# Running all eight batches in one unrolled block, without the outer hardware loop and the surplus preparation at its end

A Trainium2 kernel in raw Bass, reviewed for correctness before it was run.

## The reference

~~~python
import numpy as np
import jax
import jax.numpy as jnp
def _softmax(x, axis=-1):
    return jax.nn.softmax(x, axis=axis)
def _gelu(x):
    return jax.nn.gelu(x, approximate=True)
def _silu(x):
    return jax.nn.silu(x)
def _sigmoid(x):
    return jax.nn.sigmoid(x)
def _layernorm(x, axis=-1, eps=1e-05):
    m = jnp.mean(x, axis=axis, keepdims=True)
    v = jnp.var(x, axis=axis, keepdims=True)
    return (x - m) / jnp.sqrt(v + eps)
def _scatter_add(tgt, idx, src, axis=0):
    return tgt.at[idx].add(src)
def _segment_sum(src, seg, n):
    return jax.ops.segment_sum(src, seg, n)
kernel_name = 'mk_prb_d1_jaxref_r8_603534'
def setup_inputs(seed: int=0):
    np.random.seed(seed)
    _w = jnp.asarray
    def _L0_attn_setup():
        import jax, jax.numpy as jnp
        import numpy as np
        N_HEAD = 16
        MIN_CTX = 32
        FULL_CTX = 128
        def _pruning_ratio(T):
            if T < MIN_CTX:
                return 1.0
            if T >= FULL_CTX:
                return 0.2
            progress = (T - MIN_CTX) / (FULL_CTX - MIN_CTX)
            return 0.5 - 0.3 * progress
        key = jax.random.key(seed)
        ks = jax.random.split(key, 3)
        B, T, C = (2, 256, 128)
        x = jax.random.normal(ks[0], (B, T, C), jnp.float32)
        w_attn = jax.random.normal(ks[1], (3 * C, C), jnp.float32) * 0.02
        b_attn = jnp.zeros((3 * C,), jnp.float32)
        w_proj = jax.random.normal(ks[2], (C, C), jnp.float32) * 0.02
        b_proj = jnp.zeros((C,), jnp.float32)
        return {'x': x, 'w_attn': w_attn, 'b_attn': b_attn, 'w_proj': w_proj, 'b_proj': b_proj}
    _L0_attn_in = _L0_attn_setup()
    def _L0_ffn_setup():
        import jax, jax.numpy as jnp
        import numpy as np
        B, S, D_MODEL, D_FF, E, R, TOP_K = (4, 256, 128, 512, 8, 16, 2)
        key = jax.random.key(seed)
        ks = jax.random.split(key, 9)
        sd = 1.0 / np.sqrt(D_MODEL)
        return {'hidden_states': jax.random.normal(ks[0], (B, S, D_MODEL), jnp.float32), 'wi': jax.random.normal(ks[1], (D_FF, D_MODEL), jnp.float32) * sd, 'bi': jax.random.normal(ks[2], (D_FF,), jnp.float32) * 0.01, 'wo': jax.random.normal(ks[3], (D_MODEL, D_FF), jnp.float32) * (1.0 / np.sqrt(D_FF)), 'bo': jax.random.normal(ks[4], (D_MODEL,), jnp.float32) * 0.01, 'lora_A': jax.random.normal(ks[5], (E, R, D_MODEL), jnp.float32) * sd, 'lora_B': jax.random.normal(ks[6], (E, D_FF, R), jnp.float32) * 0.02, 'gate_w': jax.random.normal(ks[7], (E, D_MODEL), jnp.float32) * sd, 'gate_b': jax.random.normal(ks[8], (E,), jnp.float32) * 0.01}
    _L0_ffn_in = _L0_ffn_setup()
    _d = {'L0_attn_x': _L0_attn_in['x'], 'L0_attn_w_attn': _L0_attn_in['w_attn'], 'L0_attn_b_attn': _L0_attn_in['b_attn'], 'L0_attn_w_proj': _L0_attn_in['w_proj'], 'L0_attn_b_proj': _L0_attn_in['b_proj'], 'L0_ffn_wi': _L0_ffn_in['wi'], 'L0_ffn_bi': _L0_ffn_in['bi'], 'L0_ffn_wo': _L0_ffn_in['wo'], 'L0_ffn_bo': _L0_ffn_in['bo'], 'L0_ffn_lora_A': _L0_ffn_in['lora_A'], 'L0_ffn_lora_B': _L0_ffn_in['lora_B'], 'L0_ffn_gate_w': _L0_ffn_in['gate_w'], 'L0_ffn_gate_b': _L0_ffn_in['gate_b']}
    _x0 = _d['L0_attn_x']
    _d['L0_attn_x'] = jax.random.normal(jax.random.fold_in(jax.random.key(seed), 1), (8, 512, 128), dtype=_x0.dtype)
    del _x0
    return _d
def reference(L0_attn_x, L0_attn_w_attn, L0_attn_b_attn, L0_attn_w_proj, L0_attn_b_proj, L0_ffn_wi, L0_ffn_bi, L0_ffn_wo, L0_ffn_bo, L0_ffn_lora_A, L0_ffn_lora_B, L0_ffn_gate_w, L0_ffn_gate_b):
    def _L0_attn_ref(x, w_attn, b_attn, w_proj, b_proj):
        import jax, jax.numpy as jnp
        import numpy as np
        N_HEAD = 16
        MIN_CTX = 32
        FULL_CTX = 128
        def _pruning_ratio(T):
            if T < MIN_CTX:
                return 1.0
            if T >= FULL_CTX:
                return 0.2
            progress = (T - MIN_CTX) / (FULL_CTX - MIN_CTX)
            return 0.5 - 0.3 * progress
        B, T, C = x.shape
        nh = N_HEAD
        hd = C // nh
        neg_inf = jnp.float32(-jnp.inf)
        qkv = x @ w_attn.T + b_attn
        q, k, v = jnp.split(qkv, 3, axis=2)
        to_heads = lambda t: t.reshape(B, T, nh, hd).transpose(0, 2, 1, 3)
        q, k, v = (to_heads(q), to_heads(k), to_heads(v))
        att = jnp.einsum('bhid,bhjd->bhij', q, k) / jnp.sqrt(jnp.float32(hd))
        i = jnp.arange(T)
        causal = i[None, :] <= i[:, None]
        att = jnp.where(causal[None, None], att, neg_inf)
        S = jax.nn.relu(att[:, 0])
        S = S.at[..., 0].set(0.0)
        S = S * (1.0 - jnp.eye(T, dtype=S.dtype))
        S_shifted = jnp.concatenate([jnp.zeros((B, 1, T), S.dtype), S[:, :-1]], axis=1)
        FF = jnp.cumsum(S_shifted, axis=1)
        att = att - FF[:, None]
        ratio = _pruning_ratio(T)
        memory_budget = max(1, int(T * ratio))
        if ratio < 1.0:
            FF_mod = jnp.where(causal[None], FF, jnp.inf)
            sorted_idx = jnp.argsort(FF_mod, axis=-1)
            rank = jnp.argsort(sorted_idx, axis=-1)
            eff_k = jnp.minimum(memory_budget - 1, i + 1)
            keep = rank < eff_k[None, :, None]
            keep = keep | jnp.eye(T, dtype=bool)[None]
            att = jnp.where(keep[:, None], att, neg_inf)
        y = jax.nn.softmax(att, axis=-1) @ v
        y = y.transpose(0, 2, 1, 3).reshape(B, T, C)
        return y @ w_proj.T + b_proj
    def _L0_ffn_ref(hidden_states, wi, bi, wo, bo, lora_A, lora_B, gate_w, gate_b):
        import jax, jax.numpy as jnp
        import numpy as np
        B, S, D_MODEL, D_FF, E, R, TOP_K = (4, 256, 128, 512, 8, 16, 2)
        logits = jnp.einsum('bsd,ed->bse', hidden_states, gate_w) + gate_b
        scores = jax.nn.softmax(logits, axis=-1)
        top_v, top_i = jax.lax.top_k(scores, TOP_K)
        val_sum = top_v.sum(axis=-1)
        out = jnp.zeros_like(hidden_states)
        for e in range(E):
            count = (top_i == e).sum(axis=-1).astype(hidden_states.dtype)
            gate = count * val_sum
            inter = jnp.einsum('bsd,fd->bsf', hidden_states, wi) + bi + jnp.einsum('bsr,fr->bsf', jnp.einsum('bsd,rd->bsr', hidden_states, lora_A[e]), lora_B[e])
            h = jax.nn.relu(inter)
            expert_out = jnp.einsum('bsf,df->bsd', h, wo) + bo
            out = out + gate[..., None] * expert_out
        return out
    x = L0_attn_x
    xn = _layernorm(x, axis=-1)
    x = x + _L0_attn_ref(xn, L0_attn_w_attn, L0_attn_b_attn, L0_attn_w_proj, L0_attn_b_proj) + _L0_ffn_ref(xn, L0_ffn_wi, L0_ffn_bi, L0_ffn_wo, L0_ffn_bo, L0_ffn_lora_A, L0_ffn_lora_B, L0_ffn_gate_w, L0_ffn_gate_b)
    return x
_drawn_inputs = setup_inputs
def setup_inputs(seed=0):
    import zlib
    import numpy as np
    out = dict(_drawn_inputs(seed))
    spreads = {'L0_attn_b_attn': (0.0, 0.531), 'L0_attn_b_proj': (0.0, 0.1)}
    factors = {'L0_attn_w_attn': 8.0,
     'L0_attn_w_proj': 3.586,
     'L0_ffn_bi': 8.0,
     'L0_ffn_bo': 6.371,
     'L0_ffn_gate_b': 23.412}
    for name, (base, spread) in spreads.items():
        noise = np.random.default_rng([zlib.crc32(name.encode()), seed]).standard_normal(out[name].shape)
        drawn = base * np.exp(spread * noise) if base else spread * noise
        out[name] = jnp.asarray(drawn.astype(out[name].dtype))
    for name, factor in factors.items():
        out[name] = (out[name] * factor).astype(out[name].dtype)
    return out
~~~

## The kernel before

This version passed the check below.

Parts that the change does not touch are left out, as marked.

~~~python
from contextlib import ExitStack
import concourse.bass as bass
from concourse import mybir
F32 = mybir.dt.float32
BF16 = mybir.dt.bfloat16
ALU = mybir.AluOpType
ACT = mybir.ActivationFunctionType
AX = mybir.AxisListType.X
P = 128
B, T, C = 8, 512, 128
XN = 4
STEPS = 4
NH, HD = 16, 8
NA = T // P
HALF = ((0, 1), (2, 3))
FF, NE, R = 512, 8, 16
NF = FF // P
KEEP = max(1, int(T * 0.2)) - 1
SCALE = 1.0 / HD ** 0.5
EPS = 1e-5
BIG = 1.0e30
MARK = -3.0e38
FAST = 2
SLACK = 8 * FAST
HALVINGS = 8
REACH = 1.25
AIM = KEEP - SLACK / 2 + 0.5
PADS = SLACK
ROUNDS = -(-KEEP // 8)
WIDE = PADS + T
VW = HD + 1
OW = 512 // NH
Q_PART = (0, 0, 1, 1, 0, 2)
K_PART = (0, 1, 0, 1, 2, 0)
ROWS = 96
UNITS = [(a, h, 4 // w) for a, w in ((0, 1), (1, 2), (2, 4), (3, 4)) for h in range(0, NH, 4 // w)]
NU = len(UNITS)
LAST = [max(u for u in range(NU) if UNITS[u][0] == a) for a in range(NA)]
HEADS_TO = [sum(x[2] for x in UNITS[:u + 1]) for u in range(NU)]
OFF = [P * a * (a + 1) // 2 for a in range(NA + 1)]
FOFF = [sum(T - P * x for x in range(c)) for c in range(NA + 1)]
NS_RING, NT_RING, NM_RING = 3, 2, 2
NA_RING, NP_RING = 6, 6
LAG_T, LAG_P = 3, 4
OUT_LAG, OT_LAG, YT_LAG = 1, 2, 4
TAIL = 13
QUAD = 4
GROUPS = NH // QUAD
GROUP_OF = [GROUPS * a + h // QUAD for a, h, g in UNITS]
ENDS_GROUP = [u + 1 == NU or GROUP_OF[u + 1] != GROUP_OF[u] for u in range(NU)]
PLACE_OF = {(a, h + j): (u, (a + 1) * j) for u, (a, h, g) in enumerate(UNITS) for j in range(g)}
NG = NA * GROUPS
HIDDEN_AT = (14, 17, 20, 23)
FFN_JOBS = [("z", 1, "act"), ("mask0", 3, "dve"), ("mask1", 4, "dve")] + \
    [(f"h{f}{j}", HIDDEN_AT[f] + j, "act") for f in range(NF) for j in range(2)] + \
    [("down0", 28, "dve"), ("down1", 30, "dve")]
ATT_JOBS = [(f"ot{a}", LAST[a] + LAG_P + OT_LAG, "dve") for a in range(NA)] + \
    [(f"yt{a}", LAST[a] + LAG_P + YT_LAG, "act") for a in range(NA)] + \
    [("proj0", 40, "dve"), ("proj1", LAST[3] + LAG_P + YT_LAG + 2, "dve")]
PREP_AT = {
# ... lines 61 to 71 left out
    "top1_narrow": (39, 37), "top1_wide": (39, 38), "replace1_narrow": (39, 39), "replace1_wide": (39, 40),
    "flag": (40, 41),
    "mask_0": (40, 42), "mask_1": (40, 45), "mask_2": (40, 48), "mask_3": (40, 50),
}
SECOND_AT = {
    "moments": 23, "root": 23, "norm": 24, "xt": 26, "q": 27, "k": 29, "gate": 30, "route": 31, "choices": 32,
    "share": 34, "rest_q": 28, "second_q": 29, "third_q": 30, "rest_k": 30, "second_k": 31, "third_k": 32,
}
PREP_JOBS = [("xt", "act"), ("q", "act"), ("k", "act"), ("gate", "dve"), ("v", "dve")] + \
    [(f"s{c}", "act") for c in range(NA)] + [(f"f{a}", "dve") for a in range(NA)] + [("flag", "dve")]
EARLY = ("moments", "root", "norm", "xt", "q", "k", "rest_q", "second_q", "third_q", "rest_k", "second_k", "third_k",
         "gate", "route", "choices", "share")
NW = 14
SETUP_JOBS = [("w_attn", 0), ("small", 7), ("rows", 7), ("w_in", 12), ("w_out", 12), ("lora_b", 12)]
class Plan:
    def __init__(self, steps, preps, setup):
        self.setup = setup
        self.late = range(preps)
        self.early = range(0 if setup else 1, preps + 1)
        jobs = [(o, (name, 0), "act") for name, o in SETUP_JOBS] if setup else []
        for k in range(steps):
            jobs += [(NU * k + o, (name, k), who) for name, o, who in FFN_JOBS + ATT_JOBS]
        jobs += [(self.slot(name, n), (name, n), who) for name, who in PREP_JOBS
                 for n in (self.early if name in EARLY else self.late)]
        jobs.sort(key=lambda x: x[0])
        self.at, self.number, self.place, self.reads, self.last = {}, {}, {}, {}, []
        counts = {"act": 0, "dve": 0}
        for i, (t, key, who) in enumerate(jobs):
            self.at.setdefault(t, []).append(key)
            self.number[key] = i
            if key[0][0] == "h" and key[0][2] == "1":
                self.place[key] = self.place[key[0][:2] + "0", key[1]]
                self.last[self.place[key]] = key
            else:
                self.place[key] = len(self.last)
                self.last.append(key)
            counts[who] += 1
            self.reads[key] = (who, counts[who])
    def slot(self, name, n):
        if n not in (self.early if name in EARLY else self.late):
            return None
        if self.setup:
            return PREP_AT[name][0] if n == 0 else SECOND_AT[name]
        return PREP_AT[name][1] + NU * n
def build(nc, x, w_attn, b_attn, w_proj, b_proj, wi, bi, wo, bo, lora_a, lora_b, gate_w, gate_b, out):
    ctx = ExitStack()
    with ctx:
        def sb(name, shape, dt=F32):
            return ctx.enter_context(nc.sbuf_tensor(name, shape, dt))
        def sem(name):
            return ctx.enter_context(nc.semaphore(name))
# ... lines 123 to 219 left out
        def bank(name):
            return ctx.enter_context(nc.psum_tensor(name, [P, 512], F32))
# ... lines 222 to 225 left out
        names = ["w_in", "x_in", "const", "w_prep", "scored", "masked", "shifted", "turned", "weighed",
                 "summed", "taken", "m_full", "act_read", "dve_read", "varred", "rooted", "xn_done",
                 "limited", "ruled", "centred", "split", "stacked", "less_done", "exp_done",
                 "hot_wide", "scanned", "nf_done", "halved", "counted", "rested", "parted", "again",
                 "selected", "mask_done", "h_sum", "stored", "dve_chain", "pool_chain",
                 "act_chain", "sel", "zeroed", "zeroed_1", "w_first", "w_rows"]
        s = {n: sem(n) for n in names}
        w_in, x_in, const, w_prep = s["w_in"], s["x_in"], s["const"], s["w_prep"]
        scored, masked, shifted, turned = s["scored"], s["masked"], s["shifted"], s["turned"]
        weighed, summed, taken = s["weighed"], s["summed"], s["taken"]
        m_full, act_read, dve_read = s["m_full"], s["act_read"], s["dve_read"]
        varred, rooted, xn_done, split, stacked = s["varred"], s["rooted"], s["xn_done"], s["split"], s["stacked"]
        less_done, exp_done, hot_wide = s["less_done"], s["exp_done"], s["hot_wide"]
        scanned, nf_done, selected, mask_done = s["scanned"], s["nf_done"], s["selected"], s["mask_done"]
        h_sum, stored = s["h_sum"], s["stored"]
        dve_chain, pool_chain, act_chain, sel = s["dve_chain"], s["pool_chain"], s["act_chain"], s["sel"]
        zeroed, halved, counted, rested, parted = s["zeroed"], s["halved"], s["counted"], s["rested"], s["parted"]
        zeroed_1, w_first, w_rows = s["zeroed_1"], s["w_first"], s["w_rows"]
        again, limited, ruled, centred = s["again"], s["limited"], s["ruled"], s["centred"]
        x_d = x.rearrange("b (a p) c -> b p a c", p=P)
        out_d = out.rearrange("b (a p) c -> b p a c", p=P)
        def run_block(i, steps, preps, setup=False):
            plan = Plan(steps, preps, setup)
            into = (lambda n: n % 2) if setup else (lambda n: (n + 1) % 2)
            x_into = (lambda n: n % XN) if setup else (lambda n: (n + 1) % XN)
            at = plan.slot
            nth = (lambda n: n) if setup else (lambda n: n - 1)
            end = NU * max(steps, 1) + TAIL
            def full(name, k):
                return plan.number[name, k] + 1
            def wait_full(eng, name, k):
                eng.wait_ge(m_full, full(name, k))
            def wait_read(eng, name, k):
                who, n = plan.reads[name, k]
                eng.wait_ge(act_read if who == "act" else dve_read, n)
            def groups_to(u):
                return NG * (u // NU) + GROUP_OF[u % NU] + 1
            def m_bank(name, k):
                return ps_m[plan.place[name, k] % NM_RING]
            with nc.Block() as block:
                def store(sp, k, part):
                    wait_read(sp, ("proj0", "proj1")[part], k)
                    lo, hi = ((0, NA - 1), (NA - 1, NA))[part]
                    b = i * STEPS + k
                    sp.dma_start(out_d[bass.ds(b, 1), :, lo:hi, :].rearrange("o p a c -> p (o a) c"),
                                 res[:, lo:hi, :]).then_inc(stored, 16)
                @block.sync
                def _(sp):
                    if setup:
                        sp.dma_start(xs[:, 0, :, :], x_d[0]).then_inc(x_in, 16)
                        sp.dma_start(raw_attn, w_attn.rearrange("(t p) c -> p t c", p=P)).then_inc(w_first, 16)
                        sp.dma_start(raw_bqk[:, :], b_attn[0:2 * P].rearrange("(t p) -> t p", p=P)).then_inc(w_first, 16)
                        sp.dma_start(raw_wi, wi.rearrange("(f p) c -> p f c", p=P)).then_inc(w_in, 16)
                        sp.dma_start(raw_wo, wo).then_inc(w_in, 16)
                        for f in range(NF):
                            sp.dma_start(raw_b[:, f], lora_b[:, P * f:P * f + P, :].rearrange("e p r -> p e r"))\
                                .then_inc(w_in, 16)
                        sp.dma_start(raw_a, lora_a.rearrange("e r c -> (e r) c")).then_inc(w_in, 16)
                        sp.dma_start(raw_wp, w_proj).then_inc(w_in, 16)
                        sp.dma_start(raw_gate[:, :], gate_w).then_inc(w_in, 16)
                        sp.dma_start(raw_bi[:, :], bi.rearrange("(f p) -> f p", p=P)).then_inc(w_in, 16)
                        sp.dma_start(bias_row[:, 0:P], b_attn[2 * P:3 * P].rearrange("(o p) -> o p", o=1))\
                            .then_inc(w_in, 16)
                        sp.dma_start(bias_row[:, P:P + NE], gate_b.rearrange("(o p) -> o p", o=1)).then_inc(w_in, 16)
                        sp.dma_start(bias2[:, 0, :], b_proj.rearrange("(o p) -> o p", o=1)).then_inc(w_in, 16)
                        sp.dma_start(bias2[:, 1, :], bo.rearrange("(o p) -> o p", o=1)).then_inc(w_in, 16)
                    def fetch(n):
                        if nth(n) >= 1:
                            sp.wait_ge(x_in, 16 * nth(n))
                        if n >= XN - 1:
                            wait_read(sp, "down1", n - (XN - 1))
                        if setup:
                            b = n
                        elif n + 1 < STEPS:
                            b = i * STEPS + (n + 1)
                        else:
                            b = (n + 1 - STEPS) + (B - STEPS) - i * (B - STEPS)
                        sp.dma_start(xs[:, x_into(n), :, :],
                                     x_d[bass.ds(b, 1)].rearrange("o p a c -> p (o a) c")).then_inc(x_in, 16)
                    def make_stacks(n):
                        if not setup:
                            sp.wait_ge(scored, NU * n)
                        for t in range(2):
                            if setup:
                                sp.wait_ge((zeroed, zeroed_1)[n], 2)
                            sp.wait_ge(split, 2 * nth(n) + t + 1)
                            stack, part = ((qs, Q_PART), (ks, K_PART))[t]
                            for j in range(len(part)):
                                sp.dma_start(stack[8 * j:8 * j + 8, into(n), :, :], parts[:, t, part[j], :])\
                                    .then_inc(stacked, 16)
                    fetch(1)
                    if setup:
                        make_stacks(0)
                        sp.wait_ge(w_prep, 3)
                        for j in range(2):
                            sp.dma_start(bias_rows[0:3, j, :, :], bias_part[:, j, :, :, :]).then_inc(w_rows, 16)
                        sp.wait_ge(w_rows, 32)
                    for k in range(steps):
                        if k >= 1:
                            make_stacks(k)
                            store(sp, k - 1, 1)
                        if k + 2 <= preps:
                            fetch(k + 2)
                        store(sp, k, 0)
                    make_stacks(preps)
                    if steps:
                        store(sp, steps - 1, 1)
                        sp.wait_ge(stored, 32 * steps)
                    sp.wait_ge(stacked, 192 * len(plan.early))
                @block.gpsimd
                def _(pool):
                    chain = [0]
                    def link(ins):
                        chain[0] += 1
                        ins.then_inc(pool_chain, 1)
                        pool.wait_ge(pool_chain, chain[0])
                    if setup:
                        link(nc.gpsimd.memset(ident[:, :], 0.0))
                        nc.gpsimd.affine_select(out=ident[:, :], in_=ident[:, :], compare_op=ALU.not_equal, fill=1.0,
                                                base=0, pattern=[[-1, P]], channel_multiplier=1).then_inc(const, 1)
                        link(nc.gpsimd.memset(minus_half[:, :], -0.5))
                        link(nc.gpsimd.memset(half_mark[:, :], -MARK / 2))
                        link(nc.gpsimd.memset(not_first[:, :], 1.0))
# ... lines 349 to 357 left out
                        link(nc.gpsimd.iota(query[:, :], pattern=[[P, NA]], base=1, channel_multiplier=1,
                                            allow_small_or_imprecise_dtypes=True))
                        link(nc.gpsimd.iota(pad_no[:, :, :], pattern=[[0, NA], [1, PADS]], base=0, channel_multiplier=0,
                                            allow_small_or_imprecise_dtypes=True))
                        nc.gpsimd.memset(va[:, :, :, :], 1.0).then_inc(const, 1)
                    def pool_prepares(n, t):
                        if setup and n == 0 and t == at("third_k", 0) + 1:
                            for stack in (qs, ks):
                                nc.gpsimd.memset(stack[:, 1].rearrange("p h t -> p (h t)").bitcast(F32), 0.0)\
                                    .then_inc(zeroed_1, 1)
                        if t == at("root", n):
                            pool.wait_ge(varred, nth(n) + 1)
                            if setup:
                                pool.wait_ge(pool_chain, chain[0])
                            nc.gpsimd.tensor_tensor(rstd[:, :], var[:, :], minus_half[:, :], ALU.pow).then_inc(rooted, 1)
                            pool.wait_ge(rooted, nth(n) + 1)
                            nc.gpsimd.tensor_tensor(shift[:, :], minus_mean[:, :], rstd[:, :], ALU.mult).then_inc(centred, 1)
                        for j in range(2):
                            if t == at(("rest_q", "rest_k")[j], n):
                                wait_read(pool, ("q", "k")[j], n)
                                if n >= 1 and not setup:
                                    wait_full(pool, f"h{NF - 1}1", n - 1)
                                nc.gpsimd.tensor_tensor(rest[:, j, :], qk32[:, j, :], parts[:, j, 0, :], ALU.subtract)\
                                    .then_inc(rested, 1)
                            if t == at(("third_q", "third_k")[j], n):
                                pool.wait_ge(parted, 2 * nth(n) + j + 1)
                                nc.gpsimd.tensor_tensor(parts[:, j, 2, :], rest[:, j, :], parts[:, j, 1, :],
                                                        ALU.subtract).then_inc(split, 1)
                        for a in range(NA):
                            if t == at(f"s{a}", n):
# ... lines 388 to 399 left out
                            link(nc.gpsimd.affine_select(out=edge, in_=edge, compare_op=ALU.not_equal, fill=0.0,
                                                         base=0, pattern=[[-1, P]], channel_multiplier=1))
                            if not setup:
                                pool.wait_ge(masked, NH * NA * n)
                            nc.gpsimd.tensor_tensor(mask[:, into(n), OFF[a]:OFF[a + 1]], nf[:, OFF[a]:OFF[a + 1]],
                                                    work[:, a, PADS:PADS + P * (a + 1)], ALU.subtract)\
                                .then_inc(mask_done, 1)
                    for t in range(end):
                        k, o = divmod(t, NU)
                        if k < steps:
                            a, h0, g = UNITS[o]
                            w = P * (a + 1)
                            for j in range(g):
                                col = ar[:, t % NA_RING, w * j:w * j + w]
                                pool.wait_ge(masked, NH * NA * k + HEADS_TO[o] - g + j + 1)
                                nc.gpsimd.tensor_scalar(col, col, -1.0, mx[:, t % NA_RING, j:j + 1], ALU.mult, ALU.add)\
                                    .then_inc(shifted, 1)
                        for n in range(preps + 1):
                            pool_prepares(n, t)
                        if k < steps:
                            for f in range(NF):
                                if o == dict((n, q) for n, q, _ in FFN_JOBS)[f"h{f}1"] + 1:
# ... lines 422 to 427 left out
                def _(act):
                    chain = [0]
                    def link(ins):
                        chain[0] += 1
                        ins.then_inc(act_chain, 1)
                    def copy(dst, src, name, k, last=True, **kw):
                        ins = nc.scalar.activation(dst, src, ACT.Identity, **kw)
                        ins.then_inc(act_read if last else act_chain, 1)
                    def weights(name):
                        m = m_bank(name, 0)
                        if name == "w_attn":
                            copy(wq[:, :].rearrange("c (d h) -> c d h", d=HD),
                                 m[:, 0:128].rearrange("c (h d) -> c d h", d=HD), name, 0, False)
                            copy(wk[:, :].rearrange("c (d h) -> c d h", d=HD),
                                 m[:, 128:256].rearrange("c (h d) -> c d h", d=HD), name, 0, False)
                            copy(wv[:, :], m[:, 256:384], name, 0, False)
                            copy(bqk_col[:, 0:1], m[:, 384:385], name, 0, False, scale=SCALE)
                            copy(bqk_col[:, 1:2], m[:, 385:386], name, 0)
                        elif name == "w_in":
# ... lines 447 to 451 left out
                        elif name == "small":
                            copy(a_t[:, :], m[:, 0:128], name, 0, False)
                            copy(wp_t[:, :], m[:, 128:256], name, 0, False)
                            copy(gate_t[:, :], m[:, 256:264], name, 0, False)
                            copy(bi_col[:, :], m[:, 264:268], name, 0)
                        elif name == "rows":
                            copy(bias_b[:, :], m[:, 0:P + NE], name, 0)
                    def act_prepares(n, t):
# ... lines 460 to 466 left out
                        if t == at("choices", n):
                            act.wait_ge(less_done, nth(n) + 1)
                            nc.scalar.activation(expd[:, :, :], less[:, :, :], ACT.Exp).then_inc(exp_done, 1)
                            if n >= 1 and not setup:
                                wait_full(act, "mask1", n - 1)
                            for j in range(2):
# ... lines 473 to 480 left out
                        for a in range(NA):
                            if t == at(f"mask_{a}", n):
                                act.wait_ge(selected, n + 1)
                                data = work[:, a, PADS:PADS + P * (a + 1)]
                                nc.scalar.activation(data, data, ACT.Relu, bias=half_mark[:, :])\
                                    .then_inc(limited, 1)
                        r, odd = divmod(t - at("search", n), 2) if n in plan.late else (-1, 0)
                        if 0 <= r < HALVINGS and not odd:
                            act.wait_ge(halved, (HALVINGS + 1) * n + r + 1)
# ... lines 490 to 495 left out
                    for t in range(end):
                        k, o = divmod(t, NU)
                        for name, n in plan.at.get(t, []):
                            if plan.reads[name, n][0] != "act":
                                continue
                            wait_full(act, name, n)
# ... lines 502 to 504 left out
                            elif name == "xt":
                                if n >= 1 and not setup:
                                    wait_full(act, f"h{NF - 1}1", n - 1)
                                copy(xnt[:, into(n), :], m[:, :], name, n)
                            elif name in ("q", "k"):
                                j = ("q", "k").index(name)
                                if nth(n) >= 1:
                                    act.wait_ge(split, 2 * nth(n))
                                    act.wait_ge(stacked, 192 * nth(n))
                                if setup:
                                    wait_read(act, "w_attn", 0)
                                copy(qk32[:, j, :], m[:, :], name, n, False, bias=bqk_col[:, j:j + 1],
                                     scale=(SCALE, 1.0)[j])
                                copy(parts[:, j, 0, :], m[:, :], name, n, bias=bqk_col[:, j:j + 1],
                                     scale=(SCALE, 1.0)[j])
                            elif name[0] == "s":
                                j = int(name[1])
                                if n >= 1:
                                    act.wait_ge(scanned, NA * (n - 1) + j + 1)
                                if setup:
                                    act.wait_ge(const, 2)
                                w = T - P * j
                                nc.scalar.activation(s0[:, FOFF[j]:FOFF[j] + w], m[:, 0:w], ACT.Relu,
                                                     scale=not_first[:, min(j, 1):min(j, 1) + 1]).then_inc(act_read, 1)
                            elif name == "z":
                                if n >= 1:
# ... lines 531 to 543 left out
                        u = t - LAG_T
                        if 0 <= u < NU * steps:
                            a, h0, g = UNITS[u % NU]
                            act.wait_ge(turned, u + 1)
# ... lines 548 to 550 left out
                            nc.scalar.activation(pr[:, u % NP_RING, 0:w], ps_t[u % NT_RING][:, 0:w], ACT.Exp, scale=-1.0)\
                                .then_inc(weighed, 1)
                        for kk in range(steps):
                            for a in range(NA):
                                if t == NU * kk + LAST[a] + LAG_P + OUT_LAG:
# ... lines 556 to 562 left out
                def _(pe):
                    def fill(name, n):
                        i_place = plan.place[name, n]
                        if i_place >= NM_RING:
                            wait_read(pe, *plan.last[i_place - NM_RING])
                        m = m_bank(name, n)
                        c = into(n)
# ... lines 570 to 723 left out
                def _(dve):
# ... lines 725 to 729 left out
                    def constants():
# ... lines 731 to 748 left out
                        link(nc.vector.reciprocal(reach[:, :], query[:, :]))
                        link(nc.vector.tensor_scalar(reach[:, :], reach[:, :], REACH * KEEP, 1.0, ALU.mult, ALU.min))
                        link(nc.vector.tensor_scalar(all_low[:, :], query[:, :], KEEP + 0.5, None, ALU.is_lt))
                        for a in range(NA):
                            w = P * (a + 1)
                            link(nc.vector.memset(few[:, a:a + 1], float(w - AIM if a < 2 else w - 2 * AIM)))
                    def moments(n):
                        c = into(n)
# ... lines 757 to 779 left out
                    def route(n):
                        wait_full(dve, "gate", n)
                        if setup:
                            wait_read(dve, "rows", 0)
                        if nth(n) >= 1:
                            dve.wait_ge(hot_wide, 2 * nth(n))
                        m = m_bank("gate", n)
                        nc.vector.tensor_tensor(
                            logit[:, :, :], m[:, 0:NA * NE].rearrange("p (a e) -> p a e", e=NE),
                            bias_b[:, P:P + NE].rearrange("p (o e) -> p o e", o=1).to_broadcast([P, NA, NE]), ALU.add)\
                            .then_inc(dve_read, 1)
                        dve.wait_ge(dve_read, plan.reads["gate", n][1])
                        link(choose(0))
                    def route_second(n):
# ... lines 794 to 817 left out
                    def search_start(n):
                        dve.wait_ge(dve_read, plan.reads[f"f{NA - 1}", n][1])
                        link(nc.vector.tensor_tensor(step_to[:, :], greatest[:, :], reach[:, :], ALU.mult))
                        for r in range(HALVINGS):
# ... lines 822 to 885 left out
                    def rounds_from_scratch(n):
                        wait_full(dve, "flag", n)
                        nc.vector.tensor_reduce(flag[:, :], m_bank("flag", n)[0:1, 0:NA], AX, ALU.add).then_inc(dve_read, 1)
                        dve.wait_ge(dve_read, plan.reads["flag", n][1])
                        dve.wait_ge(dve_chain, chain[0])
                        link(nc.vector.tensor_copy(flag_i[:, :], flag[:, :]))
                        failed = dve.value_load(flag_i[0:1, 0:1])
                        with dve.If(failed > 0):
                            dve.sem_clear(again)
                            nc.vector.memset(work[:, :, 0:PADS], MARK).then_inc(again, 1)
# ... lines 896 to 900 left out
                            dve.wait_ge(again, 2 + NA)
                            with dve.Fori(0, ROUNDS):
                                dve.sem_clear(again)
                                for a in range(NA):
# ... lines 905 to 910 left out
                        nc.vector.memset(flag[:, :], 0.0).then_inc(selected, 1)
                    if setup:
                        dve.wait_ge(w_first, 32)
                        nc.vector.tensor_copy(bqk_dh[:, :].rearrange("t (d h) -> t d h", d=HD),
                                              raw_bqk[:, :].rearrange("t (h d) -> t d h", d=HD)).then_inc(w_prep, 1)
                    for t in range(end):
                        k, o = divmod(t, NU)
                        for name, n in plan.at.get(t, []):
                            if plan.reads[name, n][0] != "dve":
                                continue
                            m = m_bank(name, n)
                            if name == "v":
                                wait_full(dve, name, n)
                                if setup:
                                    wait_read(dve, "rows", 0)
                                    dve.wait_ge(const, 2)
# ... lines 927 to 934 left out
                            elif name == "gate":
                                route(n)
                            elif name == "flag":
                                rounds_from_scratch(n)
                            elif name[0] == "f":
                                a = int(name[1])
                                wait_full(dve, name, n)
                                if n >= 1 and a == 0:
                                    dve.wait_ge(mask_done, NA * n)
                                nc.vector.tensor_scalar(nf[:, OFF[a]:OFF[a + 1]], m[:, 0:P * (a + 1)], -1.0, None,
                                                        ALU.mult, ALU.min, accum_out=greatest[:, a:a + 1])\
                                    .then_inc(dve_read, 1)
                            elif name[0:4] == "mask":
                                j = int(name[4])
                                wait_full(dve, name, n)
                                wait_read(dve, "z", n)
                                if n >= 1:
                                    wait_full(dve, f"h{NF - 1}1", n - 1)
                                    dve.wait_ge(split, 2 * n)
                                nc.vector.tensor_tensor(zm[:, j, :], m[:, :], z[:, :], ALU.mult).then_inc(dve_read, 1)
                            elif name[0:4] == "down":
                                wait_full(dve, name, n)
                                for a in HALF[int(name[4])]:
                                    ins = nc.vector.scalar_tensor_tensor(
                                        out=down[:, a, :], in0=m[:, P * a:P * a + P], scalar=vsum[:, n % 2, a:a + 1],
                                        in1=xs[:, n % XN, a, :], op0=ALU.mult, op1=ALU.add)
                                ins.then_inc(dve_read, 1)
                            elif name[0:2] == "ot":
                                a = int(name[2])
                                wait_full(dve, name, n)
                                if n >= 1:
                                    wait_full(dve, f"yt{a}", n - 1)
                                o3 = m[:, :].rearrange("p (h d) -> p h d", d=OW)
                                link(nc.vector.reciprocal(rec[:, :].rearrange("p (h o) -> p h o", o=1),
                                                          o3[:, :, HD:VW]))
                                nc.vector.tensor_tensor(
                                    y[:, a, :, :], o3[:, :, 0:HD],
                                    rec[:, :].rearrange("p (h o) -> p h o", o=1).to_broadcast([P, NH, HD]), ALU.mult)\
                                    .then_inc(dve_read, 1)
                            elif name[0:4] == "proj":
# ... lines 975 to 979 left out
                                nc.vector.tensor_tensor(res[:, lo:hi, :].rearrange("p a c -> p (a c)"),
                                                        m[:, 0:P * (hi - lo)],
                                                        down[:, lo:hi, :].rearrange("p a c -> p (a c)"), ALU.add)\
                                    .then_inc(dve_read, 1)
                        if k < steps:
                            a, h0, g = UNITS[o]
                            w = P * (a + 1)
# ... lines 987 to 991 left out
                            for j in range(g):
                                nc.vector.tensor_tensor_reduce(
                                    out=ar[:, t % NA_RING, w * j:w * j + w], in0=ps_s[t % NS_RING][:, w * j:w * j + w],
                                    in1=mask[:, k % 2, OFF[a]:OFF[a + 1]], scale=1.0, scalar=MARK, op0=ALU.add, op1=ALU.max,
                                    accum_out=mx[:, t % NA_RING, j:j + 1]).then_inc(masked, 1)
                        for n in range(preps + 1):
                            if t == at("moments", n):
                                moments(n)
                                if setup and n == 0:
                                    constants()
                            if t == at("route", n):
# ... lines 1003 to 1005 left out
                            for c in range(NA):
                                if t == at(f"scan{c}", n):
                                    forget(n, c)
                            if n not in plan.late:
                                continue
                            if t == at("search", n) - 1:
                                search_start(n)
                            r, odd = divmod(t - at("search", n), 2)
                            if 0 <= r < HALVINGS:
                                (search_step if odd else search_count)(n, r)
                            for width, tiles in (("narrow", (0, 1, 2)), ("wide", (3,))):
                                if t == at(f"under_{width}", n):
                                    under_threshold(n, tiles)
                            if t == at("reach", n):
                                in_reach()
                            for width, tiles in (("narrow", (0, 1, 2)), ("wide", (3,))):
                                if t == at(f"marks_{width}", n):
                                    marks(tiles)
                            for r in range(FAST):
                                for width, tiles in (("narrow", (0, 1)), ("wide", (2, 3))):
                                    if t == at(f"top{r}_{width}", n):
                                        eight_largest(tiles)
                                for width, tiles in (("narrow", (0, 1, 2)), ("wide", (3,))):
                                    if t == at(f"replace{r}_{width}", n):
                                        replace_largest(tiles)
            with nc.Block() as clear:
                @clear.sync
                def _(sp):
                    for one in s.values():
                        sp.sem_clear(one)
        run_block(0, 0, 1, setup=True)
        with nc.Fori(0, B // STEPS) as i:
            run_block(i, STEPS, STEPS)
_INS = ['L0_attn_x', 'L0_attn_w_attn', 'L0_attn_b_attn', 'L0_attn_w_proj', 'L0_attn_b_proj', 'L0_ffn_wi', 'L0_ffn_bi',
        'L0_ffn_wo', 'L0_ffn_bo', 'L0_ffn_lora_A', 'L0_ffn_lora_B', 'L0_ffn_gate_w', 'L0_ffn_gate_b']
def kernel(**inputs):
    import numpy as _np
    import concourse.bacc as _bacc
    from concourse import mybir as _mybir
    from concourse.bass_utils import run_bass_kernel_spmd as _run
    nc = _bacc.Bacc("TRN2", target_bir_lowering=False, num_devices=1)
    arrays, args = {}, []
    for name in _INS:
        a = _np.ascontiguousarray(inputs[name])
        arrays[f"in_{name}"] = a
        args.append(nc.dram_tensor(f"in_{name}", a.shape, _mybir.dt.from_np(a.dtype), kind="ExternalInput").ap())
    out = nc.dram_tensor("out", (8, 512, 128), _mybir.dt.float32, kind="ExternalOutput").ap()
    build(nc, *args, out)
    r = _run(nc, [arrays], core_ids=[0])
    return r.results[0]["out"]
~~~

## The change

The main block used to hold four steps and run twice in a hardware loop, each pass preparing the next pass's batches and so doing useless preparation at the very end. The change unrolls all eight batches into one block after the setup block, which removes the loop's back edge and one clearing of the semaphores. Preparation now stops at the last real batch: seven late preparations and six early ones follow what setup already did. Batch numbers become plain integers, and the fetches, stack copies and one wait are trimmed to the new counts.

~~~diff
--- before.py
+++ after.py
@@ -8,9 +8,9 @@
 AX = mybir.AxisListType.X
 P = 128
 B, T, C = 8, 512, 128
 XN = 4
-STEPS = 4
+STEPS = B
 NH, HD = 16, 8
 NA = T // P
 HALF = ((0, 1), (2, 3))
 FF, NE, R = 512, 8, 16
@@ -86,9 +86,9 @@
 class Plan:
     def __init__(self, steps, preps, setup):
         self.setup = setup
         self.late = range(preps)
-        self.early = range(0 if setup else 1, preps + 1)
+        self.early = range(0, preps + 1) if setup else range(1, preps)
         jobs = [(o, (name, 0), "act") for name, o in SETUP_JOBS] if setup else []
         for k in range(steps):
             jobs += [(NU * k + o, (name, k), who) for name, o, who in FFN_JOBS + ATT_JOBS]
         jobs += [(self.slot(name, n), (name, n), who) for name, who in PREP_JOBS
@@ -243,9 +243,9 @@
         zeroed_1, w_first, w_rows = s["zeroed_1"], s["w_first"], s["w_rows"]
         again, limited, ruled, centred = s["again"], s["limited"], s["ruled"], s["centred"]
         x_d = x.rearrange("b (a p) c -> b p a c", p=P)
         out_d = out.rearrange("b (a p) c -> b p a c", p=P)
-        def run_block(i, steps, preps, setup=False):
+        def run_block(steps, preps, setup=False):
             plan = Plan(steps, preps, setup)
             into = (lambda n: n % 2) if setup else (lambda n: (n + 1) % 2)
             x_into = (lambda n: n % XN) if setup else (lambda n: (n + 1) % XN)
             at = plan.slot
@@ -265,9 +265,9 @@
             with nc.Block() as block:
                 def store(sp, k, part):
                     wait_read(sp, ("proj0", "proj1")[part], k)
                     lo, hi = ((0, NA - 1), (NA - 1, NA))[part]
-                    b = i * STEPS + k
+                    b = k
                     sp.dma_start(out_d[bass.ds(b, 1), :, lo:hi, :].rearrange("o p a c -> p (o a) c"),
                                  res[:, lo:hi, :]).then_inc(stored, 16)
                 @block.sync
                 def _(sp):
@@ -295,12 +295,10 @@
                         if n >= XN - 1:
                             wait_read(sp, "down1", n - (XN - 1))
                         if setup:
                             b = n
-                        elif n + 1 < STEPS:
-                            b = i * STEPS + (n + 1)
                         else:
-                            b = (n + 1 - STEPS) + (B - STEPS) - i * (B - STEPS)
+                            b = n + 1
                         sp.dma_start(xs[:, x_into(n), :, :],
                                      x_d[bass.ds(b, 1)].rearrange("o p a c -> p (o a) c")).then_inc(x_in, 16)
                     def make_stacks(n):
                         if not setup:
@@ -320,15 +318,17 @@
                         for j in range(2):
                             sp.dma_start(bias_rows[0:3, j, :, :], bias_part[:, j, :, :, :]).then_inc(w_rows, 16)
                         sp.wait_ge(w_rows, 32)
                     for k in range(steps):
+                        if k in plan.early:
+                            make_stacks(k)
                         if k >= 1:
-                            make_stacks(k)
                             store(sp, k - 1, 1)
-                        if k + 2 <= preps:
+                        if k + 2 < preps:
                             fetch(k + 2)
                         store(sp, k, 0)
-                    make_stacks(preps)
+                    if setup:
+                        make_stacks(preps)
                     if steps:
                         store(sp, steps - 1, 1)
                         sp.wait_ge(stored, 32 * steps)
                     sp.wait_ge(stacked, 192 * len(plan.early))
@@ -949,9 +949,9 @@
                                 wait_full(dve, name, n)
                                 wait_read(dve, "z", n)
                                 if n >= 1:
                                     wait_full(dve, f"h{NF - 1}1", n - 1)
-                                    dve.wait_ge(split, 2 * n)
+                                    dve.wait_ge(split, 2 * min(n, preps - 1))
                                 nc.vector.tensor_tensor(zm[:, j, :], m[:, :], z[:, :], ALU.mult).then_inc(dve_read, 1)
                             elif name[0:4] == "down":
                                 wait_full(dve, name, n)
                                 for a in HALF[int(name[4])]:
@@ -1032,11 +1032,10 @@
                 @clear.sync
                 def _(sp):
                     for one in s.values():
                         sp.sem_clear(one)
-        run_block(0, 0, 1, setup=True)
-        with nc.Fori(0, B // STEPS) as i:
-            run_block(i, STEPS, STEPS)
+        run_block(0, 1, setup=True)
+        run_block(STEPS, STEPS - 1)
 _INS = ['L0_attn_x', 'L0_attn_w_attn', 'L0_attn_b_attn', 'L0_attn_w_proj', 'L0_attn_b_proj', 'L0_ffn_wi', 'L0_ffn_bi',
         'L0_ffn_wo', 'L0_ffn_bo', 'L0_ffn_lora_A', 'L0_ffn_lora_B', 'L0_ffn_gate_w', 'L0_ffn_gate_b']
 def kernel(**inputs):
     import numpy as _np
~~~

## The check

The check is the build for the chip, then a run in the instruction-level simulator with its race detector on. The run must end, and the outputs must be finite and agree with the reference within bounds. The ways it can end:

A. it passes
B. a data race: two accesses to the same memory (SBUF, PSUM or DRAM) that nothing orders, a PSUM bank conflict among them
C. a semaphore race: a wait that different increments can meet, or an increment or clear that is not ordered with a wait and can change what the wait sees
D. deadlock or hang: instructions wait on each other for ever, whether the build finds the cycle, the simulator stops, or the run times out
E. NaN or inf turns up in an output or on the way
F. wrong values: finite, but they differ from the reference by more than the check allows
G. a read of memory that was never written or still holds another tile's data, or an access out of bounds
H. the build refuses the kernel: no space, an operand or instruction that the hardware rules do not allow, or a check of the builder such as low-precision accumulation
I. the chip stops the program with an error

## The review, before the run

**Coverage of batches.** Setup has `preps=1`, so late covers n=0 and early covers n=0 and 1: batch 0 is fully prepared and batch 1 half prepared. The main call is `run_block(STEPS, STEPS - 1)`, with `steps=8` and `preps=7`. There preparation n serves batch n+1. Late is 0..6, giving batches 1..7. `range(1, preps)` is 1..6, giving batches 2..7. Nothing is missing or doubled.

**x ring.** Main fetches n=1, then `if k + 2 < preps` gives n=2..6. With `b = n + 1` these are batches 2..7, written to slot (n+1)%4. Step n reads `xs[:, n % XN, a, :]`, so the slots agree. Fetch 3 overwrites slot 0 after `down1` of step 0, and fetch 6 overwrites slot 3 after `down1` of step 3. Fetch k+2 waits for `down1` of step k-1, so SP cannot block itself. Each fetch after the first waits for the preceding total of `x_in`.

**Stacks.** Main calls `make_stacks(k)` for k=1..6. Each call issues 12 DMAs worth 16, so 192. The total is 1152, equal to `192 * len(plan.early)`. Step 7 needs early 6, which exists. The wait `scored >= NU*n` still keeps stack n off the half that step n-1 reads. Setup still makes stacks 0 and 1.

**Stores.** Two per step give 256 = `32 * steps`. At k=7 the stack call is skipped, but `store(6,1)`, `store(7,0)` and the final `store(7,1)` remain. Output batches are disjoint.

**Waits that expected a preparation beside every step.** This is the real danger: early 7 and late 7 no longer exist, although steps 6 and 7 still run.
- `mask` at step n waited for `split >= 2*n`, which protects `zm` against the preparation's use of `rest`. Six early preparations give 12, so 14 at step 7 would hang. `2 * min(n, preps - 1)` gives 12, the end of the last preparation. Steps 1..6 keep their old value.
- `mask_done`: step 7 needs late 6; the seven late preparations give 28.
- `hot_wide`, `xt`, `v` and `vsum`: a step uses the preparation of lower index, so step 7 needs index 6.
- Waits from preparation n on `h31` or `mask1` of step n-1 point only to steps 0..5.

**None slots.** `at()` returns None for early 0 and now for n=7 in both groups. Arithmetic on the search slot is guarded by `n in plan.late` on ACT and DVE. Each kind of None already occurred in the old main block (early at 0, late at `preps`).

**PSUM ring m.** Places, `plan.last` and read counts are computed from the job list. Steps 1..5 repeat the old pattern, while steps 6 and 7 only lose jobs. Removing jobs cannot put more fills between `h{f}0` and `h{f}1`.

**Time range.** `end` is 8·44+13 = 365. The last late job is `mask_3` of n=6, at 50+264 = 314.

**Other rings.** `ar`, `pr`, `ps_s` and `ps_t` are indexed by t or u inside one block. Continuing to t=351 needs only the reuse waits that already served earlier turns. `masked` reaches 512 and `scored` 352.

**Clearing.** All `x_in`, `stacked` and `stored` DMAs have a consumer or final wait before the clear block. Setup to main uses the same Block boundary as before.

**Build.** `bass.ds` with a Python integer was already used in setup. Seven copies of the rare `dve.If` path replace four; SBUF and PSUM allocation is unchanged. `i` is gone from the signature and its shown uses are gone.

**Numerics.** The arithmetic and buffer parities per batch are the same.

**Least trusted place:** the omitted PE and ACT lines. A wait there in step k on early or late index k, like the `split` one, would hang at step 7. The visible index conventions argue against a second one.

Chances: A 0.84, B 0.03, C 0.02, D 0.06, E 0.005, F 0.015, G 0.01, H 0.015, I 0.005.

Forecast: A

## The result

The version passed the check. It also gave the right result on a Trainium2 chip.

## An earlier try

An earlier version of this change deadlocked:

~~~text
DeadlockException: Deadlock detected!
simulate(): machine quiescent with 13 timeline(s) still parked — deadlock:
  core 0 I-1026: parked on SemWait { wait: SyncWait { sync_type: semaphore, id: 113, ant_name: Some("dve_read"), wait_mode: sem_ge_imm, wait_value: Some(120), wait_reg: None }, receive_overhead_ns: 0 }
  core 0 I-13209: parked on SemWait { wait: SyncWait { sync_type: semaphore, id: 120, ant_name: Some("split"), wait_mode: sem_ge_imm, wait_value: Some(14), wait_reg: None }, receive_overhead_ns: 7 }
  core 0 I-13211: parked on DeviceAcquire { device: Engine { engine: DVE, component: WAIT_STAGE }, role: OTHER, parts: DeviceParts { mask: 65535, mode: 0 } }
  core 0 I-2344: parked on SemWait { wait: SyncWait { sync_type: semaphore, id: 105, ant_name: Some("masked"), wait_mode: sem_ge_imm, wait_value: Some(461), wait_reg: None }, receive_overhead_ns: 35 }
  core 0 I-2346: parked on DeviceAcquire { device: Engine { engine: Pool, component: WAIT_STAGE }, role: OTHER, parts: DeviceParts { mask: 65535, mode: 0 } }
  core 0 I-2348: parked on DeviceAcquire { device: Engine { engine: Pool, component: WAIT_STAGE }, role: OTHER, parts: DeviceParts { mask: 65535, mode: 0 } }
[cut]
~~~

From that version to this one:

~~~diff
--- before.py
+++ after.py
@@ -944,19 +944,19 @@
                                 nc.vector.tensor_scalar(nf[:, OFF[a]:OFF[a + 1]], m[:, 0:P * (a + 1)], -1.0, None,
                                                         ALU.mult, ALU.min, accum_out=greatest[:, a:a + 1])\
                                     .then_inc(dve_read, 1)
                             elif name[0:4] == "mask":
                                 j = int(name[4])
                                 wait_full(dve, name, n)
                                 wait_read(dve, "z", n)
                                 if n >= 1:
                                     wait_full(dve, f"h{NF - 1}1", n - 1)
-                                    dve.wait_ge(split, 2 * n)
+                                    dve.wait_ge(split, 2 * min(n, preps - 1))
                                 nc.vector.tensor_tensor(zm[:, j, :], m[:, :], z[:, :], ALU.mult).then_inc(dve_read, 1)
                             elif name[0:4] == "down":
                                 wait_full(dve, name, n)
                                 for a in HALF[int(name[4])]:
                                     ins = nc.vector.scalar_tensor_tensor(
                                         out=down[:, a, :], in0=m[:, P * a:P * a + P], scalar=vsum[:, n % 2, a:a + 1],
                                         in1=xs[:, n % XN, a, :], op0=ALU.mult, op1=ALU.add)
                                 ins.then_inc(dve_read, 1)
                             elif name[0:2] == "ot":
~~~

## Which parts matter

Each of these was run through the same check:

- the change without its part at lines 12 to 12 (from `STEPS = 4`) of the kernel before: produced NaN or inf ("output 0 (8, 512, 128): relative error nan (under 2e-2 is asked for); farthest at (4, 0, 0): nan for 0.014090955257415771; 262144 of 524288 elements are not finite")
- the change without its part at lines 90 to 90 (from `self.early = range(0 if setup else 1, preps + 1)`) of the kernel before: deadlocked ("DeadlockException: Deadlock detected! / simulate(): machine quiescent with 22 timeline(s) still parked — deadlock: /   core 0 I-1024: parked on SemWait { wait: SyncWait { sync_type: semaphore, id: 113, ant_name: Some("dve_read"), wait_mode: sem_ge_imm, wait_value: Some(115), wait_reg: None }, receive_overhead_ns: 0 }")

## Why

The main block now runs `run_block(STEPS, STEPS - 1)` with 8 steps and 7 preparations. Main preparation n serves batch n+1. Setup did all of batch 0 and the early half of batch 1, so the main block needs late 0..6 and early 1..6.

**The `split` wait in the mask job.** The earlier try settles this place.
- In the main block, in the lines printed, only Pool's `third_q` and `third_k` raise `split`, twice per early preparation. Six of them give 12.
- The earlier try waited for `2 * n`, which is 14 at step 7. No instruction in the program could supply the last two.
- In code order, DVE reaches `mask0` of step 7 at t = 44·7 + 3 = 311. There it takes the jobs first and the score reductions after. It stopped at the job, with `masked` at 448 + 12 = 460.
- Pool, at its own t = 311, parked on `masked` 461, the first head of unit 3. The printed value fits.
- The printed `dve_read` 120 also fits the read of `proj1` of step 6, due at t = 317, which `store(6, 1)` needs. Seventy-two step jobs and forty-eight preparation jobs make 120.
- So Pool and the waiter on `dve_read` waited on DVE, and DVE waited on a preparation that does not exist.

`dve.wait_ge(split, 2 * min(n, preps - 1))` asks 12 at step 7 and leaves steps 1..6 as they were. Twelve is enough for the order: no early preparation after 6 exists to write the storage that, by the review's reading, `zm` shares with `rest` (the declaration is not printed), so step 7 has only preparation 6 to wait for.

**The early range.** The change without this part deadlocked. With `range(1, preps + 1)` the block holds early preparation 7, while `if k + 2 < preps` never fetches for n = 7. The printed 115 fits the read of `proj0` of step 6, which `store(6, 0)` needs, if `gate` 7 falls later. That would place the stop no later than t = 304. The first instruction to stall is not shown. A missing x batch is the likeliest cause.

**The step count.** The change without `STEPS = B` ran four steps once. Exactly half the output was not finite, beginning at batch 4, because nothing stored those batches. This is the only effect that run shows.

**Fetches.** Fetches 1..6 load batches 2..7 by `b = n + 1`. The old bound `<=` would have fetched n = 7, which is batch 8 of an array of eight (not run). Slot reuse is ordered by `wait_read(sp, "down1", n - (XN - 1))`.

**Stacks.** `if k in plan.early` makes six calls, and 6·12·16 = 1152 = `192 * len(plan.early)`. The old guard `k >= 1`, or an unguarded `make_stacks(preps)`, would ask `split` for 13 on SP, by `2 * nth(n) + t + 1` with n = 7 and t = 0, and hang against 12 (not run).

**Stores.** Sixteen stores give 256, which is `32 * steps`.

**What stays open.** Only two parts were run left out, and one try shows the old `split` wait. The fetch bound, the stack guard and the store indices were not tried alone. The waits on PE and in the omitted lines are covered by the pass, not by reading. The runs show no time, so any gain from dropping the loop is unmeasured.

## On a chip

A simulator pass alone is no proof for a chip. The Trainium skill's page "DMA: Bandwidth & Descriptors" warns that a count can be filled by a later transfer's early engine completions. Here the final `stored` and `stacked` waits ask for the full total, and the chip run also gave the right result, though one run does not cover every timing.

## The review in hindsight

The review was right. The deciding step was to look for waits that assumed a preparation beside every step, and to count the one in the mask job: "Six early preparations give 12, so 14 at step 7 would hang." The earlier try hung on exactly that value, and the review then argued that 12, the end of the last preparation, still protects `zm`.

It also showed that preparations 0..6 and 1..6 cover every batch, and that fetches and stack copies stop at the same index. The run with the old early range deadlocked, which fits the need for this agreement, though its first stall is not printed.

One argument was thin. "Steps 1..5 repeat the old pattern" was stated for the shared PSUM ring without listing the job order. The pass covers the order that the review did not list.

## What to carry to other kernels

When a loop is unrolled and its surplus tail work dropped, list every wait whose target grows with the step index, and compare the last step's target with the total increments that remain. A wait for work that no longer exists hangs, as `split` 14 against 12 did. Cut the producers, their fetches and their job list to the same last index; the run with the early range left long deadlocked. When clamping such a wait, check that the smaller count still covers the last real writer.
